# A change to a kernel

A Trainium2 kernel in raw Bass. Each change is traced through the code before it is run; then its result is given, and at the end why.

## The inputs

From the reference program:

~~~python
kernel_name = 'mk_perceiver_d1_seqx_r2_905a87'
~~~

The reference program's inputs, by name, type and shape:

~~~text
x: float32 [16, 128, 512]
ctx_1024: float32 [16, 2048, 512]
L0_xattn_w_cq: float32 [512]
L0_xattn_b_cq: float32 []
L0_xattn_w_c: float32 [512]
L0_xattn_b_c: float32 []
L0_xattn_w_q: float32 [512]
L0_xattn_b_q: float32 []
L0_xattn_W_l: float32 [512, 2048]
L0_xattn_b_l: float32 [512]
L0_attn_Wq: float32 [512, 512]
L0_attn_Wk: float32 [512, 512]
L0_attn_Wv: float32 [512, 512]
L0_ffn_Wg: float32 [512, 32]
L0_ffn_W1: float32 [32, 512, 256]
L0_ffn_W2: float32 [32, 256, 512]
L0_ffn_W3: float32 [32, 512, 256]
L0_ffn_Ws1: float32 [512, 512]
L0_ffn_Ws2: float32 [512, 512]
L0_ffn_Ws3: float32 [512, 512]
~~~

## The kernel

This version passes the check below. Parts that the changes do not touch are left out, as marked.

~~~python
from contextlib import ExitStack
import concourse.bass as bass
from concourse import mybir
ALU = mybir.AluOpType
ACT = mybir.ActivationFunctionType
AX = mybir.AxisListType
F32 = mybir.dt.float32
F32R = mybir.dt.float32r
I32 = mybir.dt.int32
U32 = mybir.dt.uint32
P = 128
B = 16
D = 512
KD = D // P
CTX = 2048
BANK = 512
EPS = 1e-5
class Tally:
    def __init__(self, sem, per, credit=0):
        self.sem, self.per, self.credit = sem, per, credit
    def value(self, batch, k):
        return batch * self.per + (self.credit + k)
# ... lines 23 to 26 left out
class Memory:
    def __init__(self, nc, stack, phase):
        self.nc, self.stack, self.phase = nc, stack, phase
    def sb(self, name, shape, dt=F32):
        return self.stack.enter_context(self.nc.sbuf_tensor(f"{self.phase}_{name}", shape, dt))
    def ps(self, name, shape):
        return self.stack.enter_context(self.nc.psum_tensor(f"{self.phase}_{name}", shape, F32))
    def sem(self, name):
        return self.stack.enter_context(self.nc.semaphore(f"{self.phase}_{name}"))
    def tally(self, name, per, credit=0):
        return Tally(self.sem(name), per, credit)
# ... lines 38 to 42 left out
def cross_attention(nc, x, ctx_rows, ctx_cols, w_cq, w_c, w_q, b_cq, b_c, b_q, W_lT, b_l, ident_in, x1_out):
    QC = CTX // BANK
    RC = 8
    NJ = CTX // RC // P
    KH = KD // 2
    NU = 2 * QC
    UNIT = KH * BANK
    RAW = 4
    RING = 8
    KZ = 4 * KD
    with ExitStack() as stack:
# ... lines 54 to 207 left out
            def step(b, r, more):
                if more >= 1:
                    for u in range(RAW, NU):
                        load_cols(b + 1, u)
                    if more >= 2:
                        load_x(b + 2, r)
                    for h in range(NU):
                        load_rows(b + 1, h)
                if more >= 2:
                    load_cols(b + 2, 0)
                    load_cols(b + 2, 1)
                sp.wait_ge(x1_done.sem, x1_done.value(b, 1))
                sp.nop(nofuse=True)
                sp.dma_start(x1_out[b], x1[:]).then_inc(x1_stored.sem, 16)
                if more >= 2:
                    load_cols(b + 2, 2)
                    load_cols(b + 2, 3)
# ... lines 225 to 231 left out
        def _(pool):
            nc.gpsimd.memset(eps_pow[:, 0:1], EPS)
            nc.gpsimd.memset(eps_pow[:, 1:2], -0.5)
            nc.gpsimd.memset(ones[:], 1.0).then_inc(ones_done, 1)
            pool.wait_ge(ones_done, 1)
            def inverse_spread(b):
                pool.wait_ge(norm_steps.sem, norm_steps.value(b, 2))
                pool.nop(nofuse=True)
                nc.gpsimd.tensor_tensor(var_eps[:], mean_var[:, 1:2], eps_pow[:, 0:1], ALU.add).then_inc(rstd_steps.sem, 1)
                pool.wait_ge(rstd_steps.sem, rstd_steps.value(b, 1))
                pool.nop(nofuse=True)
                nc.gpsimd.tensor_tensor(rstd[:], var_eps[:], eps_pow[:, 1:2], ALU.pow).then_inc(rstd_steps.sem, 1)
            def x_plus_bias(b, r, i):
                pool.wait_ge(x_landed[r], i * 16 + 16)
                pool.wait_ge(x1_done.sem, x1_done.value(b, 0))
                pool.nop(nofuse=True)
                nc.gpsimd.tensor_tensor(x_bias[:], x_in[:, r, :], b_l_rows[:], ALU.add).then_inc(x_bias_done.sem, 1)
            def hold(b):
                pool.wait_ge(cT_done.sem, cT_done.value(b, 1))
                pool.wait_ge(cc2q_done.sem, cc2q_done.value(b, 0))
                pool.nop(nofuse=True)
                nc.gpsimd.tensor_copy(cT_held[:], cT[:]).then_inc(held.sem, 1)
            def token_part_low(b):
                pool.wait_ge(cq2c_hi_done.sem, cq2c_hi_done.value(b, 1))
                pool.nop(nofuse=True)
                nc.gpsimd.tensor_tensor(cq2c_lo[:], cq2c[:], cq2c_hi[:].bitcast(F32), ALU.subtract).then_inc(cq2c_lo_done.sem, 1)
            def normed_low(b):
                pool.wait_ge(cT_hi_done.sem, cT_hi_done.value(b, 1))
                pool.nop(nofuse=True)
                nc.gpsimd.tensor_tensor(cT_lo[:], cT[:], cT_hi[:].bitcast(F32), ALU.subtract).then_inc(cT_lo_done.sem, 1)
            grant(pool, x_bias_done)
            inverse_spread(0)
            pool.wait_ge(const_landed, 16 * 8)
            normed_low(0)
            def step(b, r, i, more):
                if more:
                    inverse_spread(b + 1)
                hold(b)
                x_plus_bias(b, r, i)
                token_part_low(b)
                if more:
                    normed_low(b + 1)
            with pool.Fori(0, B // 2 - 1) as i:
                for r in range(2):
                    step(i * 2 + r, r, i, True)
            step(B - 2, 0, B // 2 - 1, True)
            step(B - 1, 1, B // 2 - 1, False)
# ... lines 279 to 365 left out
            def step(b, more):
                probsT_high(b, 0)
                probsT_high(b, 1)
                rows_high(b, NU - 2)
                rows_high(b, NU - 1)
                token_exp(b)
                if more:
                    cols_high(b + 1, 0)
                    cols_high(b + 1, 1)
                probsT_high(b, 2)
                token_part(b)
                token_part_high(b)
                if more:
                    cols_high(b + 1, 2)
                    normed_turned(b + 1)
                    normed_high(b + 1)
                    normed_weighted(b + 1)
                    normed_weighted_high(b + 1)
                probsT_high(b, 3)
                if more:
                    cols_high(b + 1, 3)
                    cols_high(b + 1, 4)
                    cols_high(b + 1, 5)
                weighted_out(b)
                if more:
                    cols_high(b + 1, 6)
                    cols_high(b + 1, 7)
                    rows_high(b + 1, 0)
                    rows_high(b + 1, 1)
                weighted_high(b)
                if more:
                    rows_high(b + 1, 2)
                weighted_product_high(b)
                if more:
                    for h in range(3, NU - 2):
                        rows_high(b + 1, h)
                    exps(b + 1)
# ... lines 403 to 406 left out
        def _(dve):
            V = nc.vector
# ... lines 409 to 489 left out
            def step(b, r, i, more):
                probsT_low(b, 0)
                maximum_of_tokens(b)
                probsT_low(b, 1)
                rows_low(b, NU - 2)
                rows_low(b, NU - 1)
                sums(b)
                if more:
                    norm_moments(b + 1, 1 - r, i + r)
                token_mean(b)
                probsT_low(b, 2)
                if more:
                    norm(b + 1, 1 - r)
                    cols_low(b + 1, 0)
                    cols_low(b + 1, 1)
                    cols_low(b + 1, 2)
                probsT_low(b, 3)
                if more:
                    normed_weighted_low(b + 1)
                    for u in range(3, NU):
                        cols_low(b + 1, u)
                    chunk_maximum(b + 1, 0)
                    rows_low(b + 1, 0)
                    rows_low(b + 1, 1)
                    chunk_maximum(b + 1, 1)
                dve.wait_ge(held.sem, held.value(b, 1))
                dve.wait_ge(c2qT_hi_done.sem, c2qT_hi_done.value(b, 1))
                V.tensor_tensor(cc2q[:], turn[1][:], cT_held[:], ALU.mult).then_inc(cc2q_done.sem, 1)
                low(c2qT_lo[:], turn[1][:], c2qT_hi[:]).then_inc(c2qT_lo_done.sem, 1)
                if more:
                    rows_low(b + 1, 2)
                dve.wait_ge(cc2q_hi_done.sem, cc2q_hi_done.value(b, 1))
                low(cc2q_lo[:], cc2q[:], cc2q_hi[:]).then_inc(cc2q_lo_done.sem, 1)
                if more:
                    rows_low(b + 1, 3)
                    chunk_maximum(b + 1, 2)
                    rows_low(b + 1, 4)
                    chunk_maximum(b + 1, 3)
                    row_maximum(b + 1)
                    rows_low(b + 1, NU - 3)
                result(b)
# ... lines 531 to 605 left out
            def step(b, more):
                turn_probs(b, 0)
                turn_token_maximum(b)
                turn_probs(b, 1)
                pe.wait_ge(x1_done.sem, x1_done.value(b, 0))
                pe.wait_ge(cT_lo_done.sem, cT_lo_done.value(b, 1))
                pe.wait_ge(weight_lo, KZ // NJ)
                project(0, cT_hi, cT_lo, True, False).then_inc(c_projected.sem, 1)
                spread_maximum(b)
                gather(b, 0)
                sum_tokens(b)
                turn_probs(b, 2)
                gather(b, 1)
                if more:
                    turn_normed(b + 1)
                gather(b, 2)
                turn_probs(b, 3)
                pe.wait_ge(cq2c_lo_done.sem, cq2c_lo_done.value(b, 1))
                project(3, cq2c_hi, cq2c_lo, False, False).then_inc(c_projected.sem, 1)
                gather(b, 3)
                if more:
                    pe.wait_ge(cw_lo_done.sem, cw_lo_done.value(b + 1, 1))
                    pe.wait_ge(q2c_steps.sem, q2c_steps.value(b, 2))
                    score(b + 1, 0)
                    score(b + 1, 1)
                pe.wait_ge(c2q_done.sem, c2q_done.value(b, 1))
                if more:
                    pe.wait_ge(cT_done.sem, cT_done.value(b + 1, 1))
                for k in range(KD):
                    last = nc.tensor.transpose(turn[1][:, k * P:(k + 1) * P], c2q[:, k * P:(k + 1) * P], ident[:])
                last.then_inc(c2q_turned.sem, 1)
                if more:
                    score(b + 1, 2)
                    score(b + 1, 3)
                pe.wait_ge(c2qT_lo_done.sem, c2qT_lo_done.value(b, 1))
                project(1, c2qT_hi, c2qT_lo, False, False)
                pe.wait_ge(cc2q_lo_done.sem, cc2q_lo_done.value(b, 1))
                project(2, cc2q_hi, cc2q_lo, False, True).then_inc(z_done.sem, 1)
# ... lines 644 to 646 left out
H = 16
HD = D // H
E = 32
TOPK = 4
CAP = 1024
G = 4
NG = B // G
TOKENS = B * P
ROWS_OUT = TOKENS + 2 * P
KEPT = 2 * P
STATIC = 2 * E
FAR = E * KEPT
FAR_EACH = CAP - KEPT
NONE = FAR + E * FAR_EACH
SLOTS = NONE + P
DROPPED = 2 * NONE
RING = 4
ROWS = 2 * RING
NBLOCKS = 56
TURNS = NBLOCKS // ROWS
def self_attention_and_routing(nc, x1_in, W_qkT, W_vT, W_g, W_s13, W_s2, ident_in, before_in, normed_out, acc_out,
                               pair_of_slot, expert_count):
    CQ = 2 * D // P
    CF = 512 // P
    VW = HD + 1
    with ExitStack() as stack:
        m = Memory(nc, stack, "sa")
        with nc.sbuf_tensor("sa_k_hi", [P, KD, G * P], F32R) as k_hi, nc.sbuf_tensor("sa_k_lo", [P, KD, G * P], F32R) as k_lo, \
                nc.sbuf_tensor("sa_q0_hi", [P, KD, P], F32R) as q0_hi, nc.sbuf_tensor("sa_q0_lo", [P, KD, P], F32R) as q0_lo:
# ... lines 676 to 691 left out
        before = m.sb("before", [P, P])
# ... lines 693 to 733 left out
        empty_far = acc[:, 1, :].bitcast(I32).rearrange("p (n two) -> p n two", two=2)
        empty_near = m.sb("empty_near", [P, STATIC, 2], I32)
        SCALE = float(D) ** -0.5
        S = m.ps("scores", [P, 4, BANK])
# ... lines 738 to 742 left out
        NW = 6
# ... lines 744 to 784 left out
        R_SHIFTED, R_TAKEN, R_RANKED, ROUTE_STEPS = 11, 13, 16, 32
# ... lines 786 to 795 left out
        def q_out(c):
            return (turn + work)[c][:]
# ... lines 798 to 837 left out
            def step(g, more):
                spread_keys(g, 0)
                spread_keys(g, 1)
                for j in range(G):
                    if j + 2 < G:
                        spread_keys(g, j + 2)
                    if more and j == G - 1:
                        sp.wait_ge(probs_turned.sem, probs_turned.value(g, 4 * G))
                        sp.dma_start(x_next, x1_in[bass.ds(g * G + G, G)].rearrange("b p d -> p b d")).then_inc(x_landed.sem, 16)
                    sp.wait_ge(norm_steps.sem, norm_steps.value(g, 3 * (G + j) + 3))
                    sp.dma_start(normed_out[bass.ds((g * G + j) * P, P), :], xn_second[:, j % 2, :]).then_inc(normed_stored[j % 2].sem, 16)
                for j in range(G):
                    sp.wait_ge(acc_done.sem, acc_done.value(g, j + 1))
                    sp.dma_start(acc_out[bass.ds((g * G + j) * P, P), :], acc[:, j % 2, :]).then_inc(acc_stored[j % 2].sem, 16)
# ... lines 852 to 893 left out
            def step(g, more):
                for j in range(G):
                    inverse_spread(g, G + j)
                if more:
                    for n in range(G):
                        inverse_spread(g + 1, n)
                    zero_spread(g + 1)
                pool.wait_ge(zeroed, 16 * 7)
                pool.wait_ge(route_steps.sem, route_steps.value(g, ROUTE_STEPS))
                pool.nop(nofuse=True)
                for j in range(G):
                    for k in range(TOPK):
                        n = j * TOPK + k
                        pool.indirect_dma_start(pair_of_slot, bass.IndirectOffsetOnAxis(ap=scatter_to[:, n:n + 1], axis=0),
                                                pair[:, n, :], None, bounds_check=NONE - 1, oob_is_err=False)\
                            .then_inc(scattered.sem, 16)
                pool.wait_ge(scattered.sem, scattered.value(g, 16 * G * TOPK))
                pool.nop(nofuse=True)
                pool.sem_inc(scatter_over.sem, 1)
# ... lines 913 to 984 left out
            def step(g, more):
                for c in range(KD):
                    keys_high(g, c)
                act.wait_ge(w_lo, NW + 1)
                first_queries_high(g, 0)
                first_queries_high(g, 1)
                exps(g, 0, 0)
                first_queries_high(g, 2)
                exps(g, 0, 1)
                first_queries_high(g, 3)
                for c in range(KD):
                    queries_high(g, c)
                exps(g, 0, 2)
                exps(g, 0, 3)
                for j in range(G):
                    probsT_out(g, j, 0)
                    probsT_out(g, j, 1)
                    if j + 1 < G:
                        exps(g, j + 1, 0)
                    probsT_out(g, j, 2)
                    if j + 1 < G:
                        exps(g, j + 1, 1)
                    probsT_out(g, j, 3)
                    if j + 1 < G:
                        exps(g, j + 1, 2)
                    if j:
                        normed_high(g, G + j - 1)
                    if j + 1 < G:
                        exps(g, j + 1, 3)
                normed_high(g, 2 * G - 1)
                logits_out(g)
                shared_gate(g, 0)
                act.wait_ge(route_steps.sem, route_steps.value(g, R_SHIFTED))
                nc.scalar.activation(shifted[:], shifted[:], ACT.Exp).then_inc(route_exp_done.sem, 1)
                nc.scalar.activation(top_shifted[:], top_shifted[:], ACT.Exp).then_inc(route_exp_done.sem, 1)
                for c in range(1, CF):
                    shared_gate(g, c)
                if more:
                    for n in range(G - 1):
                        normed_high(g + 1, n)
                    move_x(g, 0)
                    normed_high(g + 1, G - 1)
                    for j in range(1, G):
                        move_x(g, j)
# ... lines 1029 to 1032 left out
        def _(dve):
            V = nc.vector
# ... lines 1035 to 1132 left out
            def place(g):
# ... lines 1134 to 1146 left out
                V.tensor_scalar(dropped[:], rank[:], float(CAP), float(DROPPED), ALU.is_ge, ALU.mult).then_inc(route_steps.sem, 1)
                V.tensor_scalar(second[:], rank[:], float(P), float(1 - STATIC * P), ALU.is_ge, ALU.mult).then_inc(route_steps.sem, 1)
                V.tensor_single_scalar(beyond[:], rank[:], float(KEPT), ALU.is_ge).then_inc(route_steps.sem, 1)
                V.tensor_tensor(pair[:, :, 1].bitcast(F32).rearrange("p (j k) -> p j k", k=TOPK), top_shifted[:],
# ... lines 1151 to 1154 left out
                dve.wait_ge(route_steps.sem, route_steps.value(g, 25))
                V.scalar_tensor_tensor(near[:], rank[:], float(STATIC), second[:], ALU.mult, ALU.add).then_inc(route_steps.sem, 1)
                dve.wait_ge(route_steps.sem, route_steps.value(g, 26))
                V.scalar_tensor_tensor(near[:], of_pair, 2.0, near[:], ALU.mult, ALU.add).then_inc(route_steps.sem, 1)
# ... lines 1159 to 1185 left out
            def step(g, more):
                for c in range(KD):
                    keys_low(g, c)
                for n in range(G):
                    v_out(g, n)
                first_queries_low(g, 0)
                first_queries_low(g, 1)
                maximum(g, 0, 0)
                first_queries_low(g, 2)
                maximum(g, 0, 1)
                first_queries_low(g, 3)
                queries_low(g, 0)
                queries_low(g, 1)
                maximum(g, 0, 2)
                queries_low(g, 2)
                queries_low(g, 3)
                maximum(g, 0, 3)
                for j in range(G):
                    if j:
                        mix_out(g, j - 1)
                        moments(g, G + j - 1)
                    if j + 1 < G:
                        maximum(g, j + 1, 0)
                    if j:
                        normed(g, G + j - 1)
                    if j + 1 < G:
                        for c in range(1, 4):
                            maximum(g, j + 1, c)
                    if j:
                        normed_low(g, G + j - 1)
                mix_out(g, G - 1)
                norm(g, 2 * G - 1)
                normed_low(g, 2 * G - 1)
                shared_inner(g, 0)
                choose(g)
                shared_inner(g, 1)
                if more:
                    norm(g + 1, 0, x_next)
                place(g)
                shared_inner(g, 2)
                if more:
                    norm(g + 1, 1, x_next)
                shared_inner(g, 3)
                if more:
                    normed_low(g + 1, 0)
                    norm(g + 1, 2, x_next)
                    normed_low(g + 1, 1)
                shared_out(g, 0)
                if more:
                    norm(g + 1, 3, x_next)
                    normed_low(g + 1, 2)
                shared_out(g, 1)
                if more:
                    normed_low(g + 1, 3)
                shared_out(g, 2)
                shared_out(g, 3)
            with dve.Fori(0, NG - 1) as i:
                step(i, True)
            step(NG - 1, False)
        @block.tensor
        def _(pe):
            grant(pe, up_done, scored, mixed_done, down_done, turned, probs_turned, logits_done)
            def turn_normed(g, n):
                j = n % G
                pe.wait_ge(norm_steps.sem, norm_steps.value(g, 3 * n + 3))
                pe.wait_ge(xnT_lo_done.sem, xnT_lo_done.value(g, n - 1))
                if n >= G:
                    pe.wait_ge(probsT_read.sem, probsT_read.value(g, 4 * (min(j + 1, G - 1) + 1)))
                for k in range(KD):
                    last = nc.tensor.transpose(turn[n % 2][:, k * P:(k + 1) * P], (xn_second if n >= G else xn_first)[:, j % 2, k * P:(k + 1) * P], ident[:])
                last.then_inc(turned.sem, 1)
            def tokens_of(j):
                return slice(j * P, (j + 1) * P)
            def project_qk(g, c, out):
                for k in range(KD):
                    cs = slice(c * P, (c + 1) * P)
                    last = product(nc, out, (wqk[0][:, k, cs], wqk[1][:, k, cs]), (xnT_hi[:, k, :], xnT_lo[:, k, :]), k == 0, k == KD - 1)
                last.then_inc(qk_done.sem, 1)
            def project_k(g, c):
                pe.wait_ge(h_steps.sem, h_steps.value(g, 0))
                project_qk(g, KD + c, S[:, c, :])
            def project_q(g, c):
                if c >= 2:
                    pe.wait_ge(v_read.sem, v_read.value(g, c + 1))
                project_qk(g, c, q_out(c))
            def from_tokens(out, j, a, w, ks, first=True):
                for k in range(ks):
                    last = product(nc, out, (a[0][:, k, tokens_of(j)], a[1][:, k, tokens_of(j)]), (w[0][:, k, :], w[1][:, k, :]), k == 0, k == ks - 1)
                return last
            def project_v(g, n):
                pe.wait_ge(acc_done.sem, acc_done.value(g, 0))
                if n >= 2:
                    pe.wait_ge(v_read.sem, v_read.value(g, n - 1))
                from_tokens(work[n % 2][:], n, (xnT_hi, xnT_lo), wv, KD).then_inc(v_done.sem, 1)
            def score(g, j, c):
                pe.wait_ge(k_spread[j % 2].sem, k_spread[j % 2].value(g, 16 * 8 * (j // 2 + 1)))
                if j == 0:
                    pe.wait_ge(k_lo_done.sem, k_lo_done.value(g, c + 1))
                    pe.wait_ge(q0_lo_done.sem, q0_lo_done.value(g, c + 1))
                    q = q0_hi[:, c, :], q0_lo[:, c, :]
                else:
                    pe.wait_ge(exp_done.sem, exp_done.value(g, 4 * (j - 1) + c + 1))
                    pe.wait_ge(q_lo_done.sem, q_lo_done.value(g, KD))
                    q = q_hi[:, c, tokens_of(j)], q_lo[:, c, tokens_of(j)]
                product(nc, S[:, c, :], q, (spread[j % 2][0][:, c, :], spread[j % 2][1][:, c, :]), True, True).then_inc(scored.sem, 1)
            def turn_probs(g, j, q):
                if q == 0:
                    pe.wait_ge(xnT_lo_done.sem, xnT_lo_done.value(g, G if j == 0 else G + max(0, j - 1)))
                if j == 0 and q < 2:
                    pe.wait_ge(q_lo_done.sem, q_lo_done.value(g, q + 1))
                pe.wait_ge(exp_done.sem, exp_done.value(g, 4 * j + q + 1))
                pe.wait_ge(probsT_read.sem, probsT_read.value(g, 4 * j + q - 1))
                for t in range(4):
                    last = nc.tensor.transpose(turn[q % 2][:, t * P:(t + 1) * P], probs[:, 4 * q + t, :], ident[:])
                last.then_inc(probs_turned.sem, 1)
            def mix(g, j, q):
                pe.wait_ge(probsT_read.sem, probsT_read.value(g, 4 * j + q + 1))
                if j == 0:
                    pe.wait_ge(v_read.sem, v_read.value(g, G))
                    pe.wait_ge(q_lo_done.sem, q_lo_done.value(g, 3 + q // 2))
                else:
                    pe.wait_ge(mix_steps.sem, mix_steps.value(g, 6 * (j - 1) + 2 + 3 * (q // 2)))
                for h in range(4 * q, 4 * q + 4):
                    last = nc.tensor.matmul(work[h // 8][:, (h % 8) * VW:(h % 8 + 1) * VW], probsT[:, h, :], v[:, j, h, :], start=True, stop=True)
                if q == 3:
                    last.then_inc(mixed_done.sem, 1)
            def gate_logits(g):
                pe.wait_ge(mix_steps.sem, mix_steps.value(g, 6 * G))
                for k in range(KD):
                    last = product(nc, work[1][0:E, :], (wg[0][:, k, :], wg[1][:, k, :]), (xnT_hi[:, k, :], xnT_lo[:, k, :]), k == 0, k == KD - 1)
                last.then_inc(logitsT_done.sem, 1)
            def turn_logits(g):
                pe.wait_ge(logitsT_read.sem, logitsT_read.value(g, 1))
                pe.nop(nofuse=True)
                for j in range(G):
                    last = nc.tensor.transpose(work[0][:, j * E:(j + 1) * E], logitsT[:, tokens_of(j)], ident[0:E, 0:E])
                last.then_inc(logits_done.sem, 1)
            def rank_pairs(g):
                pe.wait_ge(route_steps.sem, route_steps.value(g, R_TAKEN))
                for j in range(G):
                    out = work[1][:, j * E:(j + 1) * E]
                    nc.tensor.matmul(out, before[:], taken[:, j, :], start=True, stop=False)
                    for i in range(j):
                        nc.tensor.matmul(out, ones[:], taken[:, i, :], start=False, stop=False)
                    last = nc.tensor.matmul(out, ones[:], counted[:], start=False, stop=True)
                last.then_inc(ranks_done.sem, 1)
            def shared_up(g, c):
                if c < 2:
                    pe.wait_ge(exp_done.sem, exp_done.value(g, 4 * G))
                else:
                    pe.wait_ge(h_steps.sem, h_steps.value(g, 2 * (c - 1)))
                for part in range(2):
                    cs = slice((part * CF + c) * P, (part * CF + c + 1) * P)
                    for k in range(KD):
                        last = product(nc, S[:, 2 * (c % 2) + part, :], (ws13[0][:, k, cs], ws13[1][:, k, cs]),
                                       (xnT_hi[:, k, :], xnT_lo[:, k, :]), k == 0, k == KD - 1)
                last.then_inc(up_done.sem, 1)
            def shared_down(g, j):
                pe.wait_ge(hT_lo_done.sem, hT_lo_done.value(g, CF))
                if j == 0:
                    pe.wait_ge(logits_steps.sem, logits_steps.value(g, 1))
                elif j == 1:
                    pe.wait_ge(route_steps.sem, route_steps.value(g, R_RANKED))
                else:
                    pe.wait_ge(acc_done.sem, acc_done.value(g, j - 1))
                from_tokens(work[j % 2][:], j, (hT_hi, hT_lo), ws2, CF).then_inc(down_done.sem, 1)
            def step(g, more):
                pe.wait_ge(xnT_lo_done.sem, xnT_lo_done.value(g, G))
                pe.wait_ge(w_lo, 3)
                for c in range(KD):
                    project_k(g, c)
                pe.wait_ge(w_lo, 4)
                for n in range(G):
                    project_v(g, n)
                project_q(g, 0)
                project_q(g, 1)
                score(g, 0, 0)
                project_q(g, 2)
                score(g, 0, 1)
                project_q(g, 3)
                score(g, 0, 2)
                score(g, 0, 3)
                for j in range(G):
                    turn_probs(g, j, 0)
                    turn_probs(g, j, 1)
                    if j + 1 < G:
                        score(g, j + 1, 0)
                    mix(g, j, 0)
                    if j + 1 < G:
                        score(g, j + 1, 1)
                    turn_probs(g, j, 2)
                    mix(g, j, 1)
                    if j + 1 < G:
                        score(g, j + 1, 2)
                    turn_probs(g, j, 3)
                    if j + 1 < G:
                        score(g, j + 1, 3)
                    if j:
                        turn_normed(g, G + j - 1)
                    mix(g, j, 2)
                    mix(g, j, 3)
                turn_normed(g, 2 * G - 1)
                pe.wait_ge(xnT_lo_done.sem, xnT_lo_done.value(g, 2 * G))
                pe.wait_ge(w_lo, NW + 1)
                gate_logits(g)
                shared_up(g, 0)
                turn_logits(g)
                shared_up(g, 1)
                rank_pairs(g)
                shared_up(g, 2)
                shared_up(g, 3)
                if more:
                    turn_normed(g + 1, 0)
                    turn_normed(g + 1, 1)
                shared_down(g, 0)
                if more:
                    turn_normed(g + 1, 2)
                shared_down(g, 1)
                if more:
                    turn_normed(g + 1, 3)
                shared_down(g, 2)
                shared_down(g, 3)
            pe.wait_ge(const_landed, 16 * 3)
            pe.wait_ge(setup, 1)
            for n in range(G):
                turn_normed(0, n)
            with pe.Fori(0, NG - 1) as i:
                step(i, True)
            step(NG - 1, False)
HE = 256
KH = HE // P
def experts(nc, normed, pair_of_slot, W_expert, expert_count, ident_in, before_in, out):
    TABLE = (TURNS + 1) * ROWS
    OVER = FAR_EACH // P
    W13 = KD * 2 * HE
    W2 = KH * D
    AHEAD = 6
    with ExitStack() as stack:
        m = Memory(nc, stack, "ex")
        w_raw = m.sb("w_raw", [P, RING, W13 + W2])
        w13_hi = m.sb("w13_hi", [P, 2, KD, 2 * HE], F32R)
        w13_lo = m.sb("w13_lo", [P, 2, KD, 2 * HE], F32R)
        w2_hi = m.sb("w2_hi", [P, 2, KH, D], F32R)
        w2_lo = m.sb("w2_lo", [P, 2, KH, D], F32R)
        near_pair = m.sb("near_pair", [P, STATIC, 2], I32)
        far_pair = m.sb("far_pair", [P, ROWS, 2], I32)
        xg = m.sb("xg", [P, ROWS, D])
        xT_hi = m.sb("xT_hi", [P, 2, KD, P], F32R)
        xT_lo = m.sb("xT_lo", [P, 2, KD, P], F32R)
        gate = m.sb("gate", [P, 2, HE])
        h = m.sb("h", [P, 2, HE])
        hT_hi = m.sb("hT_hi", [P, 2, HE], F32R)
        hT_lo = m.sb("hT_lo", [P, 2, HE], F32R)
        y = m.sb("y", [P, ROWS, D])
        ident = m.sb("ident", [P, P])
        before = m.sb("before", [P, P])
        ones = m.sb("ones", [P, 1])
        thresholds = m.sb("thresholds", [E, OVER])
        over = m.sb("over", [E, OVER])
        count = m.sb("count", [E, 1])
        blocks = m.sb("blocks", [E, 1])
        first_block = m.sb("first_block", [E, 1])
        end_block = m.sb("end_block", [E, 1])
        expert_id = m.sb("expert_id", [E, 1])
        expert_row = m.sb("expert_row", [E, 1])
        first_row = m.sb("first_row", [E, 1])
        block_id = m.sb("block_id", [E, TABLE])
        block_row = m.sb("block_row", [E, TABLE])
        started = m.sb("started", [E, TABLE])
        parts = m.sb("parts", [E, 3 * TABLE + 1])
        row_part, expert_part, used_part = (parts[:, a * TABLE:(a + 1) * TABLE] for a in range(3))
        unused = m.sb("unused", [1, TABLE])
        table = m.sb("table", [1, 2 * TABLE + 1], I32)
        turn = [m.ps("turn0", [P, BANK]), m.ps("turn1", [P, BANK])]
        up = [m.ps("up0", [P, BANK]), m.ps("up1", [P, BANK])]
        h_turn = [m.ps("h_turn0", [P, BANK]), m.ps("h_turn1", [P, BANK])]
        down = [m.ps("down0", [P, BANK]), m.ps("down1", [P, BANK])]
        counted_ps = down[0][0:E, 0:1]
        first_ps = down[1][0:E, 0:1]
        table_ps = down[0][0:1, 0:3 * TABLE + 1]
        const_landed = m.sem("const_landed")
        setup = m.sem("setup")
        table_pe = m.sem("table_pe")
        table_steps = m.sem("table_steps")
        near_landed = m.sem("near_landed")
        weights_landed = [m.sem(f"weights_landed{s}") for s in range(RING)]
        pair_landed = [m.sem(f"pair_landed{u}") for u in range(ROWS)]
        gathered = [m.sem(f"gathered{u}") for u in range(ROWS)]
        added = m.sem("added")
        turned = m.tally("turned", 1, ROWS)
        xT_hi_done = m.tally("xT_hi_done", 1)
        xT_lo_done = m.tally("xT_lo_done", 1, 2)
        w13_hi_done = m.tally("w13_hi_done", 1)
        w13_lo_done = m.tally("w13_lo_done", 1)
        w2_hi_done = m.tally("w2_hi_done", 1)
        w2_lo_done = m.tally("w2_lo_done", 1)
        up_done = m.tally("up_done", 1, 4)
        gate_done = m.tally("gate_done", 1)
        h_steps = m.tally("h_steps", 2, 4)
        h_turned = m.tally("h_turned", 1, 2)
        hT_hi_done = m.tally("hT_hi_done", 1)
        hT_lo_done = m.tally("hT_lo_done", 1, 2)
        down_done = m.tally("down_done", 1, 4)
        y_done = m.tally("y_done", 1, 2)
        block = stack.enter_context(nc.Block())
        def turns_of_table(eng, step):
            used = eng.value_load(table[0:1, 2 * TABLE:2 * TABLE + 1], min_val=0, max_val=NBLOCKS)
            with eng.Fori(0, TURNS) as i:
                for pair in range(0, ROWS, 2):
                    with eng.If(i * ROWS + pair < used):
                        for u in (pair, pair + 1):
                            step(i * ROWS + u, u, i)
            return used
        @block.sync
        def _(sp):
            sp.dma_start(near_pair[:].rearrange("p n two -> p (n two)"), pair_of_slot[0:FAR].rearrange("(p n) two -> p (n two)", p=P)).then_inc(near_landed, 16)
            sp.dma_start(ident[:], ident_in).then_inc(const_landed, 16)
            sp.dma_start(before[:], before_in).then_inc(const_landed, 16)
            for v in range(RING):
                sp.dma_start(w_raw[:, v, :], W_expert[v]).then_inc(weights_landed[v], 16)
            def table_row(n):
                return sp.value_load(table[0:1, bass.ds(n, 1)], min_val=0, max_val=NONE)
            def fetch_pair(n, u):
                rows = pair_of_slot[bass.ds(table_row(n), P), :]
                sp.dma_start(far_pair[:, u, :], rows).then_inc(pair_landed[u], 16)
            def fetch_weights(n, s):
                expert = sp.value_load(table[0:1, bass.ds(n + TABLE, 1)], min_val=0, max_val=E - 1)
                sp.wait_ge(w2_lo_done.sem, w2_lo_done.value(n, E - RING + 1))
                sp.nop(nofuse=True)
                sp.dma_start(w_raw[:, s, :], W_expert[bass.ds(expert, 1)].rearrange("one p n -> p (one n)")).then_inc(weights_landed[s], 16)
            sp.wait_ge(table_steps, 16)
            for n in range(ROWS - 1):
                fetch_pair(n, n)
            with sp.Fori(0, E // RING - 1) as i:
                for s in range(RING):
                    sp.wait_ge(w2_lo_done.sem, w2_lo_done.value(i * RING + s, 1))
                    sp.nop(nofuse=True)
                    sp.dma_start(w_raw[:, s, :], W_expert[bass.ds(i * RING + (RING + s), 1)].rearrange("one p n -> p (one n)")).then_inc(weights_landed[s], 16)
            for n in range(RING):
                fetch_weights(n, n)
            def step(n, u, i):
                fetch_weights(n + RING, u % RING)
                sp.wait_ge(added, n * 16 + 16 * STATIC)
                sp.nop(nofuse=True)
                fetch_pair(n + ROWS - 1, (u + ROWS - 1) % ROWS)
            used = turns_of_table(sp, step)
            pairs = (used + 1) // 2
            sp.wait_ge(added, pairs * 32 + 16 * STATIC)
            sp.nop(nofuse=True)
            for s in range(RING):
                sp.wait_ge(weights_landed[s], (pairs * 2 + (2 * RING - 1 - s)) // RING * 16 + 16 * (E // RING))
                sp.nop(nofuse=True)
            for u in range(ROWS):
                sp.wait_ge(gathered[u], (pairs * 2 + (AHEAD + ROWS - 1 - u)) // ROWS * 16 + 16 * (STATIC // ROWS))
                sp.nop(nofuse=True)
                sp.wait_ge(pair_landed[u], (pairs * 2 + (2 * ROWS - 2 - u)) // ROWS * 16)
                sp.nop(nofuse=True)
        @block.gpsimd
        def _(pool):
            nc.gpsimd.memset(ones[:], 1.0)
            nc.gpsimd.iota(thresholds[:], pattern=[[P, OVER]], base=KEPT, channel_multiplier=0, allow_small_or_imprecise_dtypes=True)
            nc.gpsimd.iota(expert_id[:], pattern=[[0, 1]], base=0, channel_multiplier=1, allow_small_or_imprecise_dtypes=True)
            nc.gpsimd.iota(expert_row[:], pattern=[[0, 1]], base=FAR, channel_multiplier=FAR_EACH, allow_small_or_imprecise_dtypes=True)
            nc.gpsimd.iota(block_id[:], pattern=[[1, TABLE]], base=0, channel_multiplier=0, allow_small_or_imprecise_dtypes=True)
            nc.gpsimd.iota(block_row[:], pattern=[[P, TABLE]], base=0, channel_multiplier=0, allow_small_or_imprecise_dtypes=True).then_inc(setup, 1)
            def gather(u, pairs):
                pool.indirect_dma_start(xg[:, u, :], None, normed, bass.IndirectOffsetOnAxis(ap=pairs, axis=0)).then_inc(gathered[u], 16)
            def add_to_tokens(u, pairs):
                pool.indirect_dma_start(out, bass.IndirectOffsetOnAxis(ap=pairs, axis=0), y[:, u, :], None, compute_op=ALU.add).then_inc(added, 16)
            def gather_kept(j, u):
                pool.wait_ge(turned.sem, turned.value(j, 1 - ROWS))
                pool.nop(nofuse=True)
                gather(u, near_pair[:, j, 0:1])
            def gather_far(n, u, landed):
                pool.wait_ge(turned.sem, turned.value(n, STATIC + 1 - ROWS))
                pool.wait_ge(pair_landed[u], landed)
                pool.nop(nofuse=True)
                gather(u, far_pair[:, u, 0:1])
            def add_kept(j):
                pool.wait_ge(y_done.sem, y_done.value(j, 1))
                pool.nop(nofuse=True)
                add_to_tokens(j % ROWS, near_pair[:, j, 0:1])
            def add_far(n, u):
                pool.wait_ge(y_done.sem, y_done.value(n, STATIC + 1))
                pool.wait_ge(added, n * 16 + 16 * STATIC)
                pool.nop(nofuse=True)
                add_to_tokens(u, far_pair[:, u, 0:1])
            grant(pool, turned)
            pool.wait_ge(near_landed, 16)
            for j in range(AHEAD):
                gather_kept(j, j)
            for e in range(E):
                for j in (2 * e + AHEAD, 2 * e + AHEAD + 1):
                    if j < STATIC:
                        gather_kept(j, j % ROWS)
                    else:
                        gather_far(j - STATIC, j % ROWS, 16)
                if e:
                    pool.wait_ge(added, 32 * e)
                add_kept(2 * e)
                add_kept(2 * e + 1)
            def step(n, u, i):
                a = (u + AHEAD) % ROWS
                gather_far(n + AHEAD, a, i * 16 + 16 * ((u + AHEAD) // ROWS + 1))
                add_far(n, u)
            pool.wait_ge(table_steps, 16)
            turns_of_table(pool, step)
        @block.scalar
        def _(act):
            def high(out, src):
                return nc.scalar.activation(out, src, ACT.Copy)
            def x_high(j, u):
                act.wait_ge(turned.sem, turned.value(j, 1))
                act.wait_ge(up_done.sem, up_done.value(j, -1))
                high(xT_hi[:, u % 2], turn[u % 2][:].rearrange("p (k n) -> p k n", k=KD)).then_inc(xT_hi_done.sem, 1)
            def w13_high(v, s, landed, last):
                act.wait_ge(weights_landed[s], landed)
                if last is not None:
                    act.wait_ge(up_done.sem, up_done.value(last, 1))
                high(w13_hi[:, s % 2].rearrange("p k n -> p (k n)"), w_raw[:, s, 0:W13]).then_inc(w13_hi_done.sem, 1)
            def w2_high(v, s, last):
                if last is not None:
                    act.wait_ge(down_done.sem, down_done.value(last, 1))
                high(w2_hi[:, s % 2].rearrange("p k n -> p (k n)"), w_raw[:, s, W13:W13 + W2]).then_inc(w2_hi_done.sem, 1)
            def gate_of(j, u):
                act.wait_ge(up_done.sem, up_done.value(j, 1))
                act.wait_ge(h_steps.sem, h_steps.value(j, -2))
                nc.scalar.activation(gate[:, u % 2, :], up[u % 2][:, 0:HE], ACT.Tanh, scale=0.5).then_inc(gate_done.sem, 1)
            def h_high(j, u):
                act.wait_ge(h_turned.sem, h_turned.value(j, 1))
                act.wait_ge(down_done.sem, down_done.value(j, -1))
                high(hT_hi[:, u % 2, :], h_turn[u % 2][:, 0:HE]).then_inc(hT_hi_done.sem, 1)
            def y_out(j, u, weight, freed):
                act.wait_ge(down_done.sem, down_done.value(j, 1))
                if freed is not None:
                    act.wait_ge(added, freed)
                nc.scalar.activation(y[:, u, :], down[u % 2][:], ACT.Copy, scale=weight).then_inc(y_done.sem, 1)
            grant(act, up_done, y_done)
            x_high(0, 0)
            w13_high(0, 0, 16, None)
            x_high(1, 1)
            w2_high(0, 0, None)
            x_high(2, 2)
            w13_high(1, 1, 16, None)
            gate_of(0, 0)
            h_high(0, 0)
            gate_of(1, 1)
            def kept_step(e, r, j, u, i, first):
                s = (u // 2) % RING
                x_high(j + 3, (u + 3) % ROWS)
                if r == 0:
                    w13_high(e + 2, (s + 2) % RING, i * 16 + 16 * ((s + 2) // RING + 1), j + 1)
                else:
                    w2_high(e + 1, (s + 1) % RING, None if first and u < 2 else j - 2)
                gate_of(j + 2, (u + 2) % ROWS)
                h_high(j + 1, (u + 1) % ROWS)
                y_out(j, u, near_pair[:, bass.ds(j, 1), 1:2].rearrange("p one two -> p (one two)").bitcast(F32),
                      None if first else e * 32 + 32 * (1 - RING))
            def kept_turn(i, first):
                for u in range(ROWS):
                    kept_step(i * RING + u // 2, u % 2, i * ROWS + u, u, i, first)
            kept_turn(0, True)
            with act.Fori(1, E // RING - 1) as i:
                kept_turn(i, False)
            i = E // RING - 1
            for u in range(ROWS - 2):
                kept_step(i * RING + u // 2, u % 2, i * ROWS + u, u, i, False)
            for u in (ROWS - 2, ROWS - 1):
                j = i * ROWS + u
                x_high(j + 3, (u + 3) % ROWS)
                if u == ROWS - 2:
                    w13_high(E + 1, 1, 16 * (E // RING + 1), STATIC - 1)
                    w2_high(E, 0, STATIC - 3)
                else:
                    w13_high(E + 2, 2, 16 * (E // RING + 1), STATIC)
                gate_of(j + 2, (u + 2) % ROWS)
                h_high(j + 1, (u + 1) % ROWS)
                y_out(j, u, near_pair[:, j, 1:2].bitcast(F32), 32 * (E - RING))
            def step(n, u, i):
                j = n + STATIC
                x_high(j + 3, (u + 3) % ROWS)
                w2_high(n + E + 1, (u + 1) % RING, j - 1)
                w13_high(n + E + 3, (u + 3) % RING, i * 32 + 16 * (E // RING + 1 + (u + 3) // RING), j + 1)
                gate_of(j + 2, (u + 2) % ROWS)
                h_high(j + 1, (u + 1) % ROWS)
                act.wait_ge(pair_landed[u], i * 16 + 16)
                y_out(j, u, far_pair[:, u, 1:2].bitcast(F32), j * 16 + 16 * (2 - u % 2 - ROWS))
            act.wait_ge(table_steps, 16)
            turns_of_table(act, step)
        @block.vector
        def _(dve):
            V = nc.vector
            dve.wait_ge(setup, 1)
            dve.wait_ge(table_pe, 1)
            V.tensor_copy(count[:], counted_ps).then_inc(table_steps, 1)
            dve.wait_ge(table_steps, 1)
            V.tensor_scalar(over[:], thresholds[:], count[:], None, ALU.is_lt).then_inc(table_steps, 1)
            dve.wait_ge(table_steps, 2)
            V.reduce_sum(blocks[:], over[:], AX.X).then_inc(table_steps, 1)
            dve.wait_ge(table_steps, 3)
            dve.wait_ge(table_pe, 2)
            V.tensor_copy(first_block[:], first_ps).then_inc(table_steps, 1)
            dve.wait_ge(table_steps, 4)
            V.tensor_tensor(end_block[:], first_block[:], blocks[:], ALU.add).then_inc(table_steps, 1)
            V.scalar_tensor_tensor(first_row[:], first_block[:], -float(P), expert_row[:], ALU.mult, ALU.add).then_inc(table_steps, 1)
            V.tensor_scalar(started[:], block_id[:], first_block[:], None, ALU.is_ge).then_inc(table_steps, 1)
            dve.wait_ge(table_steps, 7)
            V.scalar_tensor_tensor(used_part, block_id[:], end_block[:], started[:], ALU.is_lt, ALU.mult).then_inc(table_steps, 1)
            V.tensor_copy(parts[:, 3 * TABLE:3 * TABLE + 1], blocks[:]).then_inc(table_steps, 1)
            dve.wait_ge(table_steps, 9)
            V.scalar_tensor_tensor(row_part, block_row[:], first_row[:], used_part, ALU.add, ALU.mult).then_inc(table_steps, 1)
            V.tensor_scalar(expert_part, used_part, expert_id[:], None, ALU.mult).then_inc(table_steps, 1)
            dve.wait_ge(table_pe, 3)
            V.tensor_scalar(unused[:], table_ps[:, 2 * TABLE:3 * TABLE], -float(NONE), float(NONE), ALU.mult, ALU.add).then_inc(table_steps, 1)
            dve.wait_ge(table_steps, 12)
            V.tensor_tensor(table[:, 0:TABLE], unused[:], table_ps[:, 0:TABLE], ALU.add).then_inc(table_steps, 1)
            V.tensor_copy(table[:, TABLE:2 * TABLE], table_ps[:, TABLE:2 * TABLE]).then_inc(table_steps, 1)
            V.tensor_copy(table[:, 2 * TABLE:2 * TABLE + 1], table_ps[:, 3 * TABLE:3 * TABLE + 1]).then_inc(table_steps, 2)
            def low(out, raw, hi):
                return V.tensor_tensor(out, raw, hi.bitcast(F32), ALU.subtract)
            def x_low(j, u):
                dve.wait_ge(xT_hi_done.sem, xT_hi_done.value(j, 1))
                low(xT_lo[:, u % 2], turn[u % 2][:].rearrange("p (k n) -> p k n", k=KD), xT_hi[:, u % 2]).then_inc(xT_lo_done.sem, 1)
            def w13_low(v, s):
                dve.wait_ge(w13_hi_done.sem, w13_hi_done.value(v, 1))
                low(w13_lo[:, s % 2].rearrange("p k n -> p (k n)"), w_raw[:, s, 0:W13],
                    w13_hi[:, s % 2].rearrange("p k n -> p (k n)")).then_inc(w13_lo_done.sem, 1)
            def w2_low(v, s):
                dve.wait_ge(w2_hi_done.sem, w2_hi_done.value(v, 1))
                low(w2_lo[:, s % 2].rearrange("p k n -> p (k n)"), w_raw[:, s, W13:W13 + W2],
                    w2_hi[:, s % 2].rearrange("p k n -> p (k n)")).then_inc(w2_lo_done.sem, 1)
            def inner(j, u):
                dve.wait_ge(gate_done.sem, gate_done.value(j, 1))
                dve.wait_ge(h_turned.sem, h_turned.value(j, -1))
                V.scalar_tensor_tensor(h[:, u % 2, :], gate[:, u % 2, :], 1.0, up[u % 2][:, 0:HE], ALU.add, ALU.mult).then_inc(h_steps.sem, 1)
                dve.wait_ge(h_steps.sem, h_steps.value(j, 1))
                V.scalar_tensor_tensor(h[:, u % 2, :], h[:, u % 2, :], 0.5, up[u % 2][:, HE:2 * HE], ALU.mult, ALU.mult).then_inc(h_steps.sem, 1)
            def h_low(j, u):
                dve.wait_ge(hT_hi_done.sem, hT_hi_done.value(j, 1))
                low(hT_lo[:, u % 2, :], h_turn[u % 2][:, 0:HE], hT_hi[:, u % 2, :]).then_inc(hT_lo_done.sem, 1)
            grant(dve, xT_lo_done, h_steps, hT_lo_done)
            x_low(0, 0)
            w13_low(0, 0)
            x_low(1, 1)
            w2_low(0, 0)
            x_low(2, 2)
            w13_low(1, 1)
            inner(0, 0)
            h_low(0, 0)
            inner(1, 1)
            def kept_turn(i, last):
                for s in range(RING):
                    e = i * RING + s
                    for r in range(2):
                        u = 2 * s + r
                        j = i * ROWS + u
                        x_low(j + 3, (u + 3) % ROWS)
                        if last and s == RING - 1:
                            if r == 0:
                                w13_low(E + 1, 1)
                                w2_low(E, 0)
                            else:
                                w13_low(E + 2, 2)
                        elif r == 0:
                            w13_low(e + 2, (s + 2) % RING)
                        else:
                            w2_low(e + 1, (s + 1) % RING)
                        inner(j + 2, (u + 2) % ROWS)
                        h_low(j + 1, (u + 1) % ROWS)
            with dve.Fori(0, E // RING - 1) as i:
                kept_turn(i, False)
            kept_turn(E // RING - 1, True)
            def step(n, u, i):
                j = n + STATIC
                x_low(j + 3, (u + 3) % ROWS)
                w2_low(n + E + 1, (u + 1) % RING)
                w13_low(n + E + 3, (u + 3) % RING)
                inner(j + 2, (u + 2) % ROWS)
                h_low(j + 1, (u + 1) % ROWS)
            turns_of_table(dve, step)
        @block.tensor
        def _(pe):
            grant(pe, h_turned, down_done)
            def turn_x(j, u, landed):
                pe.wait_ge(gathered[u], landed)
                pe.wait_ge(xT_lo_done.sem, xT_lo_done.value(j, -1))
                for k in range(KD):
                    last = nc.tensor.transpose(turn[u % 2][:, k * P:(k + 1) * P], xg[:, u, k * P:(k + 1) * P], ident[:])
                last.then_inc(turned.sem, 1)
            def go_up(j, u, v, s):
                pe.wait_ge(xT_lo_done.sem, xT_lo_done.value(j, 1))
                pe.wait_ge(w13_lo_done.sem, w13_lo_done.value(v, 1))
                pe.wait_ge(h_steps.sem, h_steps.value(j, -2))
                for k in range(KD):
                    last = product(nc, up[u % 2][:], (xT_hi[:, u % 2, k, :], xT_lo[:, u % 2, k, :]),
                                   (w13_hi[:, s % 2, k, :], w13_lo[:, s % 2, k, :]), k == 0, k == KD - 1)
                last.then_inc(up_done.sem, 1)
            def turn_h(j, u):
                pe.wait_ge(h_steps.sem, h_steps.value(j, 2))
                pe.wait_ge(hT_lo_done.sem, hT_lo_done.value(j, -1))
                for k in range(KH):
                    last = nc.tensor.transpose(h_turn[u % 2][:, k * P:(k + 1) * P], h[:, u % 2, k * P:(k + 1) * P], ident[:])
                last.then_inc(h_turned.sem, 1)
            def go_down(j, u, v, s):
                pe.wait_ge(hT_lo_done.sem, hT_lo_done.value(j, 1))
# ... lines 1791 to 1827 left out
            def step(n, u, i):
                j = n + STATIC
                turn_x(j + 3, (u + 3) % ROWS, i * 16 + 16 * (STATIC // ROWS + 1 + (u + 3) // ROWS))
                go_up(j + 2, (u + 2) % ROWS, n + E + 2, (u + 2) % RING)
                turn_h(j + 1, (u + 1) % ROWS)
                go_down(j, u, n + E, u % RING)
            turns_of_table(pe, step)
def build(nc, x, ctx_rows, ctx_cols, w_cq, w_c, w_q, b_cq, b_c, b_q, W_lT, b_l, W_qkT, W_vT, W_g, W_s13, W_s2, W_expert,
          ident, before, out):
    x1 = nc.dram_tensor("x1_rows", (B, P, D), F32).ap()
    normed = nc.dram_tensor("normed_rows", (ROWS_OUT, D), F32).ap()
    pair_of_slot = nc.dram_tensor("pair_of_slot", (SLOTS, 2), I32).ap()
    cross_attention(nc, x, ctx_rows, ctx_cols, w_cq, w_c, w_q, b_cq, b_c, b_q, W_lT, b_l, ident, x1)
    with ExitStack() as stack:
        expert_count = stack.enter_context(nc.sbuf_tensor("expert_count", [P, E], F32))
        self_attention_and_routing(nc, x1, W_qkT, W_vT, W_g, W_s13, W_s2, ident, before, normed, out, pair_of_slot, expert_count)
        experts(nc, normed, pair_of_slot, W_expert, expert_count, ident, before, out)
def kernel(x, ctx_1024, L0_xattn_w_cq, L0_xattn_b_cq, L0_xattn_w_c, L0_xattn_b_c, L0_xattn_w_q, L0_xattn_b_q,
# ... lines 1846 to 1880 left out
    ins = [nc.dram_tensor(name, a.shape, F32, kind="ExternalInput").ap() for name, a in arrays.items()]
    out = nc.dram_tensor("out", (ROWS_OUT, D), F32, kind="ExternalOutput").ap()
# ... lines 1883 to 1885 left out
~~~

## The check

Each version is built for the chip and then run in the instruction-level simulator with its race detector on. The run must end, and the outputs must be finite and agree with the reference within bounds. A version can fail by a data race, a semaphore race, a deadlock, NaN or inf, wrong values, a read of memory that it has not written, or a refusal by the build. The simulator fills memory that was never written with NaN and refuses most reads of bytes that still belong to an earlier tile.

## Change 1, to the kernel above

~~~diff
--- before.py
+++ after.py
@@ -1419,7 +1419,7 @@
     OVER = FAR_EACH // P
     W13 = KD * 2 * HE
     W2 = KH * D
-    AHEAD = 6
+    AHEAD, LEAD = 4, 5
     with ExitStack() as stack:
         m = Memory(nc, stack, "ex")
         w_raw = m.sb("w_raw", [P, RING, W13 + W2])
@@ -1514,7 +1514,7 @@
                 sp.nop(nofuse=True)
                 sp.dma_start(w_raw[:, s, :], W_expert[bass.ds(expert, 1)].rearrange("one p n -> p (one n)")).then_inc(weights_landed[s], 16)
             sp.wait_ge(table_steps, 16)
-            for n in range(ROWS - 1):
+            for n in range(LEAD):
                 fetch_pair(n, n)
             with sp.Fori(0, E // RING - 1) as i:
                 for s in range(RING):
@@ -1525,9 +1525,9 @@
                 fetch_weights(n, n)
             def step(n, u, i):
                 fetch_weights(n + RING, u % RING)
-                sp.wait_ge(added, n * 16 + 16 * STATIC)
+                sp.wait_ge(added, n * 16 + 16 * (STATIC + LEAD + 1 - ROWS + (u == 1)))
                 sp.nop(nofuse=True)
-                fetch_pair(n + ROWS - 1, (u + ROWS - 1) % ROWS)
+                fetch_pair(n + LEAD, (u + LEAD) % ROWS)
             used = turns_of_table(sp, step)
             pairs = (used + 1) // 2
             sp.wait_ge(added, pairs * 32 + 16 * STATIC)
@@ -1538,7 +1538,7 @@
             for u in range(ROWS):
                 sp.wait_ge(gathered[u], (pairs * 2 + (AHEAD + ROWS - 1 - u)) // ROWS * 16 + 16 * (STATIC // ROWS))
                 sp.nop(nofuse=True)
-                sp.wait_ge(pair_landed[u], (pairs * 2 + (2 * ROWS - 2 - u)) // ROWS * 16)
+                sp.wait_ge(pair_landed[u], (pairs * 2 + (LEAD + ROWS - 1 - u)) // ROWS * 16)
                 sp.nop(nofuse=True)
         @block.gpsimd
         def _(pool):
@@ -1586,8 +1586,8 @@
                 add_kept(2 * e + 1)
             def step(n, u, i):
                 a = (u + AHEAD) % ROWS
+                add_far(n, u)
                 gather_far(n + AHEAD, a, i * 16 + 16 * ((u + AHEAD) // ROWS + 1))
-                add_far(n, u)
             pool.wait_ge(table_steps, 16)
             turns_of_table(pool, step)
         @block.scalar
~~~

### Trace

1. The hunks, in order.
- Constants: `AHEAD` goes from 6 to 4, and `LEAD` = 5 is new. No tile changes shape.
- SP prologue: far lists prefetched into `far_pair` fall from 7 to 5, incrementing `pair_landed`.
- SP `step`: the `added` threshold falls, and the fetch index becomes n+5, slot (u+5)%8.
- SP tail: the `pair_landed` totals are restated. The `gathered` totals move through `AHEAD`.
- Pool `step`: `add_far(n, u)` now precedes `gather_far(n + AHEAD, ...)`. The kept loop also changes through `AHEAD`.

2. Pool kept loop. The prologue gathers 0..3. Trip e=0 gathers 4, 5 and adds 0, 1; e=2 gathers 8, 9 into slots 0, 1; e=29 gathers 62, 63; e=30 calls `gather_far(0, 0, 16)` and (1, 1); e=31 calls far 2, 3. Slot reuse: `turned.value(j, 1 - ROWS)` is j+1 with credit 8, so item 8 needs one real turn, item 0. The far form gives n+65, that is n+57 turns, so item n+56 is turned; it is the previous holder of the slot. The credit value rests on `grant`, whose body is left out and unchanged. `xg` reuse closes.

3. Does the shorter gather lead starve PE? The printed far step runs `turn_x(j + 3)` before `go_down(j)`. `add_far(0)` needs `y_done` for item 64, hence the turn of item 67, far 3. Far 3 was gathered at e=31, before the far loop. In middle trip n=10, `add_far(10)` needs far 13, gathered in step 9 by `gather_far(9 + 4, ...)`. So putting the add first leaves one gather in hand. The kept PE steps lie partly in lines left out. ACT's kept order, `x_high(j+3)` ahead of `y_out(j)`, asks the same: add 63 asks for item 66, far 2, gathered earlier in e=31. No cycle here.

4. SP threshold: 16*(m+62), plus 16 where u==1. Step m fetches m+5 into the slot last held by m-3. Adds through far m-3 number 64+(m-3)+1 = m+62.
- m=0: 62 adds; fetches 5, fresh slot.
- m=1: 63+1 = 64; fetches 6, fresh.
- m=2: 64; fetches 7, fresh.
- m=3: 65; fetches 8 into slot 0, far 0 added.
- m=9: 72; fetches 14 into slot 6, far 7 added, more than required.
- m=55: 117; fetches 60, below `TABLE` = 64.
Holder m-3's gather read precedes its turn, and its weight read in `y_out` precedes `y_done`, which precedes its add. The completed add covers every reader.

5. Can mixed increments meet these waits? Kept adds fly in pairs: `pool.wait_ge(added, 32 * e)` sits between pairs. The Trainium skill's DMA page warns that two DMAs in flight on one semaphore make intermediate values ambiguous. A target of 63 would fall inside the last pair. The `(u == 1)` term raises m=1 to 64; m=0 uses 62 = 2*31, a pair boundary, and the last pair is issued only after that count. From 64 upward `add_far` waits `n * 16 + 16 * STATIC`, so one add is outstanding. Each target is exact.

6. Does the fetch loop deadlock with the adds? SP step m at its strictest needs far m-2 added. Its `y_done` needs far m+1 turned, gathered in pool step m-3, fetched in SP step m-4. `gather_far(n+4)` needs fetch n+4 from SP step n-1, which waits for add n-4, or n-3 when u==1; both precede add n in pool order. `fetch_weights(n+4)` waits for w2 low number n+33, produced by DVE step n-1; ACT's `x_high` there needs far n+2, gathered in pool step n-2 and fetched in SP step n-3. All dependencies point backwards.

7. Landing counts. For `gather_far(n+4)`, i*16+16*((u+4)//8+1): n=0 asks 16 on slot 4; n=4 asks 32 on slot 0, where far 0 and far 8 have landed. A further landing in the slot waits for the add of its current holder, so the wait is unambiguous. ACT's `i * 16 + 16` also matches.

8. Tail. Fetches total 2*pairs+5, giving `(pairs * 2 + (LEAD + ROWS - 1 - u)) // ROWS`; with pairs=0, slots 0..4 give 1 and 5..7 give 0. Gathers total 2*pairs+4; slots 0..3 get one far gather beyond 8 kept ones. `added` is 64+2*pairs. All match.

9. Operands stay legal: the same DMA kinds on the same queues, and `(u == 1)` uses a Python integer. Unused lookahead rows are loaded by fetches 0..4 or the step fetches before any gather.

10. No fault emerged. The riskiest access is the overwrite of `far_pair` in SP `step`; the exact count m+62, serialised by the wait in `add_far`, closes it, and the u==1 term keeps target 63 out. The forecast is a pass, with residual doubt in the omitted PE lines.

Verdict before the run: it passes the check (chance of passing: 91 in 100).

### Result

The version passed the check. It also gave the right result on a Trainium2 chip.

## Why change 1 passed

A near version failed with a semaphore race:

~~~text
SemaphoreRace: SP (I-5766) waits for semaphore $236 ex_added >= 1008, which can be met by Pool (I-6960) (incremented it to 1008) and also by Pool (I-6965) (incremented it to 1024): on hardware the wait may pass after either.
~~~

From that version to this one:

~~~diff
--- before.py
+++ after.py
@@ -1526,5 +1526,5 @@
             def step(n, u, i):
                 fetch_weights(n + RING, u % RING)
-                sp.wait_ge(added, n * 16 + 16 * (STATIC + LEAD + 1 - ROWS))
+                sp.wait_ge(added, n * 16 + 16 * (STATIC + LEAD + 1 - ROWS + (u == 1)))
                 sp.nop(nofuse=True)
                 fetch_pair(n + LEAD, (u + LEAD) % ROWS)
~~~

The riskiest line is the SP wait before `fetch_pair(n + LEAD, ...)`, since it frees a `far_pair` slot and counts completions on `added`. Step n writes the slot of far n-3, so n+62 adds suffice; the slot's list is read by its gather, by `y_out` and by its add.

The near version waited for exactly that count everywhere. At n=1 this is 16 + 992 = 1008, the value in the message. `add_kept(2 * e)` and `add_kept(2 * e + 1)` are issued with no wait on `added` between them; only `pool.wait_ge(added, 32 * e)` separates pairs. The 63rd and 64th adds can thus be in flight together, and 1008 can be met by either. The two Pool instructions are likely these. The message states the rule; the DMA page of the Trainium skill agrees that an intermediate count of shared in-flight DMAs names no particular one.

`(u == 1)` lifts n=1 to 1024, both adds. At n=0 the target 992 is the pair boundary that Pool itself awaits. From far 0 on, `add_far` waits `n * 16 + 16 * STATIC`, so adds are serial and each target is exact. The term also acts at n=9, asking 72 adds where 71 suffice, which is harmless.

Adding before gathering does not stall: add n needs item n+3 turned, already gathered in Pool step n-1.

The trace in hindsight. The forecast was right. Step 5 decided it: it found that 63 adds would fall inside the last kept pair, which is the near version's fault, and named the term that removes it.

Step 3 is false where it says adding first "leaves one gather in hand". Before add 10 the last gather is far 13, exactly the one needed, so the spare is zero; the conclusion of no cycle stands.

Step 2's credit rested on `grant` and step 3's kept PE order on left-out lines. The pass settles in the simulator that neither deadlocks there, and the chip run gave the right result as well.

To carry over. When a prefetch distance is shortened and its wait on a shared DMA semaphore lowered, check each new target in the first trips: it must not fall between two increments that may be in flight together.
